# Per-tile hand-offs between load, split and matmul, a re-divided first tile, moved constant loads, and a tail pipelined by column halves

A Trainium2 kernel in raw Bass, reviewed for correctness before it was run.

## The reference

~~~python
import numpy as np
import jax
import jax.numpy as jnp
def _softmax(x, axis=-1):
    return jax.nn.softmax(x, axis=axis)
def _gelu(x):
    return jax.nn.gelu(x, approximate=True)
def _silu(x):
    return jax.nn.silu(x)
def _sigmoid(x):
    return jax.nn.sigmoid(x)
def _layernorm(x, axis=-1, eps=1e-05):
    m = jnp.mean(x, axis=axis, keepdims=True)
    v = jnp.var(x, axis=axis, keepdims=True)
    return (x - m) / jnp.sqrt(v + eps)
def _scatter_add(tgt, idx, src, axis=0):
    return tgt.at[idx].add(src)
def _segment_sum(src, seg, n):
    return jax.ops.segment_sum(src, seg, n)
kernel_name = 'mk_rec_standalone_d1_rec_r8_c98735'
def setup_inputs(seed: int=0):
    np.random.seed(seed)
    _w = jnp.asarray
    def _rec_inputs():
        import jax
        import jax.numpy as jnp
        _rk = jax.random.key(seed)
        r_white_features = jax.random.uniform(jax.random.fold_in(_rk, 1), (512, 5120), jnp.float32, 0.0, 1)
        r_black_features = jax.random.uniform(jax.random.fold_in(_rk, 2), (512, 5120), jnp.float32, 0.0, 1)
        return (r_white_features, r_black_features)
    r_white_features, r_black_features = _rec_inputs()
    def _L0_rec_setup():
        import jax, jax.numpy as jnp
        import numpy as np
        FEATURE_SIZE = 5120
        FIRST_HIDDEN = 512
        HALF = FIRST_HIDDEN // 2
        SECOND_HIDDEN = 32
        BATCH = 512
        def _clipped_relu(x):
            return jnp.clip(x, 0.0, 1.0)
        key = jax.random.key(seed)
        ks = jax.random.split(key, 10)
        inp = {'white_features': jax.random.uniform(ks[0], (BATCH, FEATURE_SIZE), dtype=jnp.float32), 'black_features': jax.random.uniform(ks[1], (BATCH, FEATURE_SIZE), dtype=jnp.float32), 'w_in': jax.random.normal(ks[2], (HALF, FEATURE_SIZE), dtype=jnp.float32) * 0.1, 'b_in': jnp.zeros((HALF,), dtype=jnp.float32), 'w_h1': jax.random.normal(ks[3], (SECOND_HIDDEN, FIRST_HIDDEN), dtype=jnp.float32) * 0.1, 'b_h1': jnp.zeros((SECOND_HIDDEN,), dtype=jnp.float32), 'w_h2': jax.random.normal(ks[4], (SECOND_HIDDEN, SECOND_HIDDEN), dtype=jnp.float32) * 0.1, 'b_h2': jnp.zeros((SECOND_HIDDEN,), dtype=jnp.float32), 'w_out': jax.random.normal(ks[5], (1, SECOND_HIDDEN), dtype=jnp.float32) * 0.1, 'b_out': jnp.zeros((1,), dtype=jnp.float32)}
        return inp
    _L0_rec_all = _L0_rec_setup()
    _L0_rec_in = {k: v for k, v in _L0_rec_all.items() if k in ('w_in', 'b_in', 'w_h1', 'b_h1', 'w_h2', 'b_h2', 'w_out', 'b_out')}
    del _L0_rec_all
    return {'r_white_features': r_white_features, 'r_black_features': r_black_features, 'L0_rec_w_in': _L0_rec_in['w_in'], 'L0_rec_b_in': _L0_rec_in['b_in'], 'L0_rec_w_h1': _L0_rec_in['w_h1'], 'L0_rec_b_h1': _L0_rec_in['b_h1'], 'L0_rec_w_h2': _L0_rec_in['w_h2'], 'L0_rec_b_h2': _L0_rec_in['b_h2'], 'L0_rec_w_out': _L0_rec_in['w_out'], 'L0_rec_b_out': _L0_rec_in['b_out']}
def reference(r_white_features, r_black_features, L0_rec_w_in, L0_rec_b_in, L0_rec_w_h1, L0_rec_b_h1, L0_rec_w_h2, L0_rec_b_h2, L0_rec_w_out, L0_rec_b_out):
    import jax
    import jax.numpy as jnp
    def _L0_rec_ref(white_features, black_features, w_in, b_in, w_h1, b_h1, w_h2, b_h2, w_out, b_out):
        import jax, jax.numpy as jnp
        import numpy as np
        FEATURE_SIZE = 5120
        FIRST_HIDDEN = 512
        HALF = FIRST_HIDDEN // 2
        SECOND_HIDDEN = 32
        BATCH = 512
        def _clipped_relu(x):
            return jnp.clip(x, 0.0, 1.0)
        out1 = white_features @ w_in.T + b_in
        out2 = black_features @ w_in.T + b_in
        x = _clipped_relu(jnp.concatenate([out1, out2], axis=1))
        x = _clipped_relu(x @ w_h1.T + b_h1)
        x = _clipped_relu(x @ w_h2.T + b_h2)
        return x @ w_out.T + b_out
    y = _L0_rec_ref(r_white_features, r_black_features, L0_rec_w_in, L0_rec_b_in, L0_rec_w_h1, L0_rec_b_h1, L0_rec_w_h2, L0_rec_b_h2, L0_rec_w_out, L0_rec_b_out)
    return y
_drawn_inputs = setup_inputs
def setup_inputs(seed=0):
    import zlib
    import numpy as np
    out = dict(_drawn_inputs(seed))
    spreads = {'L0_rec_b_in': (0.0, 0.1), 'L0_rec_b_h1': (0.0, 0.1), 'L0_rec_b_h2': (0.0, 0.1)}
    factors = {}
    for name, (base, spread) in spreads.items():
        noise = np.random.default_rng([zlib.crc32(name.encode()), seed]).standard_normal(out[name].shape)
        drawn = base * np.exp(spread * noise) if base else spread * noise
        out[name] = jnp.asarray(drawn.astype(out[name].dtype))
    for name, factor in factors.items():
        out[name] = (out[name] * factor).astype(out[name].dtype)
    return out
~~~

## The kernel before

This version passed the check below.

~~~python
from contextlib import ExitStack
import concourse.bass as bass
from concourse import mybir
F32 = mybir.dt.float32
F32R = mybir.dt.float32r
BF16 = mybir.dt.bfloat16
ALU = mybir.AluOpType
ACT = mybir.ActivationFunctionType
P = 128
TILES_PER_CHUNK = 2
SLOTS = 4
WARM_UP_MATMULS = 8
def build(nc, features, params, bias_rows, out):
    n_features, width = features.shape
    batch = out.shape[0]
    hidden = width - 2 * batch
    halves = hidden // P
    quarters = 4
    quarter = batch // quarters
    units = P // quarters
    assert quarter == P and batch == 512 and halves == 2
    TC = TILES_PER_CHUNK
    chunks = n_features // (P * TC)
    first_looped = 2
    last_chunks = 2
    looped = chunks - first_looped - last_chunks
    assert n_features == chunks * P * TC and looped % SLOTS == 0
    turns = looped // SLOTS
    W = slice(0, hidden)
    WHITE = slice(hidden, hidden + batch)
    BLACK = slice(hidden + batch, width)
    SIDES = (WHITE, BLACK)
    n_h1 = 2 * halves * units
    H2_AT, OUT_AT, B_IN_AT = n_h1, n_h1 + P, n_h1 + P + quarters
    n_params = B_IN_AT + halves
    assert params.shape[1] == n_params
    chunk_dram = features.rearrange("(c p t) n -> c p t n", p=P, t=TC)
    out_dram = out.rearrange("(j n) o -> j (n o)", j=quarters)
    with ExitStack() as ctx:
        def sb(name, shape, dt):
            return ctx.enter_context(nc.sbuf_tensor(name, shape, dt))
        def psum(name, shape):
            return ctx.enter_context(nc.psum_tensor(name, shape, F32))
        def sem(name):
            return ctx.enter_context(nc.semaphore(name))
        raw = [sb(f"raw{s}", [P, TC, width], F32) for s in range(SLOTS)]
        hi = [sb(f"hi{s}", [P, TC, width], F32R) for s in range(SLOTS)]
        lo = [sb(f"lo{s}", [P, TC, width], F32R) for s in range(SLOTS)]
        par = sb("par", [P, n_params], F32)
        rows = sb("rows", [1, bias_rows.shape[1]], F32)
        ones = sb("ones", [1, P], F32)
        zeros = sb("zeros", [P, batch], BF16)
        x_relu = sb("x_relu", [P, 4, batch], F32)
        x_act = sb("x_act", [P, 4, batch], F32)
        h1_act = sb("h1_act", [P, P], F32)
        h2_act = sb("h2_act", [P, P], F32)
        y = sb("y", [quarters, P], F32)
        x_acc = [psum(f"x_acc{b}", [P, batch]) for b in range(4)]
        h1_acc = psum("h1_acc", [P, 512])
        h2_acc = psum("h2_acc", [P, 512])
        y_acc = psum("y_acc", [P, 512])
        warm = psum("warm", [P, 512])
        slot_loaded = [sem(f"slot_loaded{s}") for s in range(SLOTS)]
        first_loaded = [sem(f"first_loaded{i}") for i in range(3)]
        params_loaded = sem("params_loaded")
        rows_loaded = sem("rows_loaded")
        constants_set = sem("constants_set")
        first_hi = sem("first_hi")
        first_w_hi = sem("first_w_hi")
        first_lo = sem("first_lo")
        hi_ready = sem("hi_ready")
        lo_ready = sem("lo_ready")
        chunks_used = sem("chunks_used")
        x_summed = sem("x_summed")
        x_relu_ready = sem("x_relu_ready")
        x_ready = sem("x_ready")
        h1_summed = sem("h1_summed")
        h1_ready = sem("h1_ready")
        h2_summed = sem("h2_summed")
        h2_ready = sem("h2_ready")
        y_summed = sem("y_summed")
        y_ready = sem("y_ready")
        y_stored = sem("y_stored")
        block = ctx.enter_context(nc.Block())
        @block.sync
        def _(sp):
            sp.dma_start(raw[0][:, 0, 0:BLACK.start], chunk_dram[0, :, 0, 0:BLACK.start]).then_inc(first_loaded[0], 16)
            sp.dma_start(raw[0][:, 0, BLACK], chunk_dram[0, :, 0, BLACK]).then_inc(first_loaded[1], 16)
            sp.dma_start(raw[0][:, 1, :], chunk_dram[0, :, 1, :]).then_inc(first_loaded[2], 16)
            for s in range(1, SLOTS):
                sp.dma_start(raw[s][:, :, :], chunk_dram[s]).then_inc(slot_loaded[s], 16)
            with sp.Fori(0, turns) as turn:
                for i in range(SLOTS):
                    c = turn * SLOTS + (SLOTS + i)
                    if i == 0:
                        sp.wait_ge(lo_ready, turn * SLOTS + 1)
                    else:
                        sp.wait_ge(lo_ready, turn * SLOTS + (i + 1))
                    sp.dma_start(raw[i][:, :, :], chunk_dram[c]).then_inc(slot_loaded[i], 16)
            sp.wait_ge(y_ready, 1)
            sp.dma_start(out_dram, y[:, :]).then_inc(y_stored, 16)
            sp.wait_ge(y_stored, 16)
        @block.gpsimd
        def _(pool):
            pool.memset(zeros[:, :], 0.0).then_inc(constants_set, 1)
            pool.memset(ones[:, :], 1.0).then_inc(constants_set, 1)
        @block.scalar
        def _(act):
            act.dma_start(rows[:, :], bias_rows).then_inc(rows_loaded, 16)
            act.dma_start(par[:, :], params).then_inc(params_loaded, 16)
            act.wait_ge(first_loaded[0], 16)
            act.activation(hi[0][:, 0, WHITE], raw[0][:, 0, WHITE], ACT.Copy).then_inc(first_hi, 1)
            act.wait_ge(first_loaded[1], 16)
            act.activation(hi[0][:, 0, BLACK], raw[0][:, 0, BLACK], ACT.Copy).then_inc(first_hi, 1)
            act.wait_ge(first_loaded[2], 16)
            act.activation(hi[0][:, 1, :], raw[0][:, 1, :], ACT.Copy).then_inc(hi_ready, 1)
            for s in range(1, SLOTS):
                act.wait_ge(slot_loaded[s], 16)
                act.activation(hi[s][:, :, :], raw[s][:, :, :], ACT.Copy).then_inc(hi_ready, 1)
            with act.Fori(0, turns) as turn:
                for i in range(SLOTS):
                    loads_before = 0 if i == 0 else 1
                    act.wait_ge(slot_loaded[i], turn * 16 + 16 * (loads_before + 1))
                    act.wait_ge(chunks_used, turn * SLOTS + (i + 1))
                    act.activation(hi[i][:, :, :], raw[i][:, :, :], ACT.Copy).then_inc(hi_ready, 1)
            act.wait_ge(params_loaded, 16)
            for b in range(4):
                act.wait_ge(x_summed, b + 1)
                for q in range(2):
                    cols = slice(q * batch // 2, (q + 1) * batch // 2)
                    act.activation(x_relu[:, b, cols], x_acc[b][:, cols], ACT.Relu,
                                   bias=par[:, B_IN_AT + b % 2:B_IN_AT + b % 2 + 1]).then_inc(x_relu_ready, 1)
        @block.vector
        def _(dve):
            def low_part(s, t, cols, signal):
                dve.tensor_tensor(lo[s][:, t, cols], raw[s][:, t, cols], hi[s][:, t, cols].bitcast(F32),
                                  ALU.subtract).then_inc(signal, 1)
            ALL = slice(0, width)
            TILES = slice(0, TC)
            dve.wait_ge(first_loaded[0], 16)
            dve.tensor_copy(hi[0][:, 0, W], raw[0][:, 0, W]).then_inc(first_w_hi, 1)
            dve.wait_ge(first_w_hi, 1)
            low_part(0, 0, W, first_lo)
            dve.wait_ge(first_hi, 1)
            low_part(0, 0, WHITE, first_lo)
            dve.wait_ge(first_hi, 2)
            low_part(0, 0, BLACK, first_lo)
            dve.wait_ge(hi_ready, 1)
            low_part(0, 1, ALL, lo_ready)
            for s in range(1, SLOTS):
                dve.wait_ge(hi_ready, s + 1)
                low_part(s, TILES, ALL, lo_ready)
            with dve.Fori(0, turns) as turn:
                for i in range(SLOTS):
                    dve.wait_ge(hi_ready, turn * SLOTS + (SLOTS + i + 1))
                    dve.wait_ge(chunks_used, turn * SLOTS + (i + 1))
                    low_part(i, TILES, ALL, lo_ready)
            for b in range(4):
                for q in range(2):
                    cols = slice(q * batch // 2, (q + 1) * batch // 2)
                    dve.wait_ge(x_relu_ready, 2 * b + q + 1)
                    dve.tensor_scalar(x_act[:, b, cols], x_relu[:, b, cols], 1.0, None, ALU.min).then_inc(x_ready, 1)
            dve.wait_ge(h1_summed, 1)
            dve.tensor_scalar(h1_act[:, :], h1_acc[:, 0:P], 0.0, 1.0, ALU.max, ALU.min).then_inc(h1_ready, 1)
            dve.wait_ge(h2_summed, 1)
            dve.tensor_scalar(h2_act[:, :], h2_acc[:, 0:P], 0.0, 1.0, ALU.max, ALU.min).then_inc(h2_ready, 1)
            dve.wait_ge(y_summed, 1)
            dve.tensor_copy(y[:, :], y_acc[0:quarters, 0:P]).then_inc(y_ready, 1)
        @block.tensor
        def _(pe):
            def product(b, w_part, x_part, s, t, start=False, stop=False):
                half = b % 2
                return pe.matmul(x_acc[b][:, :], w_part[s][:, t, half * P:(half + 1) * P],
                                 x_part[s][:, t, SIDES[b // 2]], start=start, stop=stop)
            def tile(s, t):
                for b in range(4):
                    product(b, hi, hi, s, t)
                for b in range(4):
                    product(b, hi, lo, s, t)
                for b in range(4):
                    last = product(b, lo, hi, s, t)
                return last
            pe.wait_ge(constants_set, 1)
            for _ in range(WARM_UP_MATMULS):
                pe.matmul(warm[:, :], zeros[:, 0:P], zeros[:, :], start=True, stop=True)
            pe.wait_ge(first_w_hi, 1)
            for side in range(2):
                pe.wait_ge(first_hi, side + 1)
                for half in range(halves):
                    product(2 * side + half, hi, hi, 0, 0, start=True)
            pe.wait_ge(first_lo, 1)
            for b in range(4):
                product(b, lo, hi, 0, 0)
            for side in range(2):
                pe.wait_ge(first_lo, side + 2)
                for half in range(halves):
                    product(2 * side + half, hi, lo, 0, 0)
            pe.wait_ge(hi_ready, 1)
            pe.wait_ge(lo_ready, 1)
            tile(0, 1).then_inc(chunks_used, 1)
            def chunk(s):
                for t in range(TC):
                    last = tile(s, t)
                return last
            pe.wait_ge(lo_ready, 2)
            chunk(1).then_inc(chunks_used, 1)
            with pe.Fori(0, turns) as turn:
                for i in range(SLOTS):
                    s = (first_looped + i) % SLOTS
                    pe.wait_ge(lo_ready, turn * SLOTS + (first_looped + i + 1))
                    chunk(s).then_inc(chunks_used, 1)
            def h1_products(b):
                for q in range(2):
                    pe.wait_ge(x_ready, 2 * b + q + 1)
                    for j in range(2 * q, 2 * q + 2):
                        last = pe.matmul(h1_acc[j * units:(j + 1) * units, 0:P], par[:, b * units:(b + 1) * units],
                                         x_act[:, b, j * quarter:(j + 1) * quarter],
                                         start=False, stop=(b == 3), skip_group_check=True)
                return last
            pe.wait_ge(lo_ready, chunks)
            for b in range(4):
                if b == 1:
                    pe.wait_ge(rows_loaded, 16)
                    pe.wait_ge(params_loaded, 16)
                    pe.wait_ge(constants_set, 2)
                    pe.matmul(h1_acc[:, 0:P], rows[:, 0:P], ones[:, :], start=True, stop=False, skip_group_check=True)
                    pe.matmul(h2_acc[:, 0:P], rows[:, P:2 * P], ones[:, :], start=True, stop=False)
                    pe.matmul(y_acc[0:quarters, 0:P], rows[:, 2 * P:2 * P + quarters], ones[:, :], start=True, stop=False)
                n = 0
                for c in range(chunks - last_chunks, chunks):
                    for t in range(TC):
                        for w_part, x_part in ((hi, hi), (hi, lo), (lo, hi)):
                            n += 1
                            last = product(b, w_part, x_part, c % SLOTS, t, stop=(n == 3 * TC * last_chunks))
                last.then_inc(x_summed, 1)
                if b >= 1:
                    h1_products(b - 1)
            h1_products(3).then_inc(h1_summed, 1)
            pe.wait_ge(h1_ready, 1)
            pe.matmul(h2_acc[:, 0:P], par[:, H2_AT:H2_AT + P], h1_act[:, :], start=False, stop=True).then_inc(h2_summed, 1)
            pe.wait_ge(h2_ready, 1)
            pe.matmul(y_acc[0:quarters, 0:P], par[:, OUT_AT:OUT_AT + quarters], h2_act[:, :],
                      start=False, stop=True).then_inc(y_summed, 1)
def kernel(r_white_features, r_black_features, L0_rec_w_in, L0_rec_b_in, L0_rec_w_h1, L0_rec_b_h1,
           L0_rec_w_h2, L0_rec_b_h2, L0_rec_w_out, L0_rec_b_out):
    import numpy as np
    import concourse.bacc as bacc
    from concourse.bass_utils import run_bass_kernel_spmd
    white, black, w_in = (np.asarray(a) for a in (r_white_features, r_black_features, L0_rec_w_in))
    w_h1, w_h2, w_out = (np.asarray(a) for a in (L0_rec_w_h1, L0_rec_w_h2, L0_rec_w_out))
    b_in, b_h1, b_h2, b_out = (np.asarray(a) for a in (L0_rec_b_in, L0_rec_b_h1, L0_rec_b_h2, L0_rec_b_out))
    batch = white.shape[0]
    units, joined = w_h1.shape
    quarters = P // units
    features = np.ascontiguousarray(np.concatenate([w_in.T, white.T, black.T], axis=1))
    h1_part = w_h1.T.reshape(joined // P, P, units).transpose(1, 0, 2).reshape(P, -1)
    h2_part = np.zeros((P, P), w_h2.dtype)
    out_part = np.zeros((P, quarters), w_out.dtype)
    for j in range(quarters):
        h2_part[j * units:(j + 1) * units, j * units:(j + 1) * units] = w_h2.T
        out_part[j * units:(j + 1) * units, j] = w_out[0]
    params = np.ascontiguousarray(np.concatenate([h1_part, h2_part, out_part, b_in.reshape(-1, P).T], axis=1))
    bias_rows = np.concatenate([np.tile(b_h1, quarters), np.tile(b_h2, quarters), np.tile(b_out, quarters)])[None]
    nc = bacc.Bacc("TRN2", target_bir_lowering=False, num_devices=1)
    arrays = {"features": features, "params": params, "bias_rows": bias_rows}
    ins = [nc.dram_tensor(n, a.shape, mybir.dt.from_np(a.dtype), kind="ExternalInput").ap() for n, a in arrays.items()]
    out = nc.dram_tensor("out", (batch, 1), F32, kind="ExternalOutput").ap()
    build(nc, *ins, out)
    result = run_bass_kernel_spmd(nc, [arrays], core_ids=[0])
    return result.results[0]["out"]
~~~

## The change

The change shortens start-up and tail of a three-pass hi/lo fp32r product. The first two chunks are loaded tile by tile, the first tile's rounding is shared between ScalarE and VectorE, and `hi_ready` and `lo_ready` now count tiles, so TensorE can begin a tile's hi×hi products before its low part exists. The small parameter loads move to the sync queue behind the first feature loads. At the end, the last tile's products are issued in two column halves, so that the bias and ReLU of the first half can start while TensorE finishes the second.

~~~diff
--- before.py
+++ after.py
@@ -8,8 +8,11 @@
 ACT = mybir.ActivationFunctionType
 P = 128
 TILES_PER_CHUNK = 2
 SLOTS = 4
+EARLY = 2
+FIRST_LOOPED = 2
+LAST_CHUNKS = 2
 WARM_UP_MATMULS = 8
 def build(nc, features, params, bias_rows, out):
     n_features, width = features.shape
     batch = out.shape[0]
@@ -20,17 +23,19 @@
     units = P // quarters
     assert quarter == P and batch == 512 and halves == 2
     TC = TILES_PER_CHUNK
     chunks = n_features // (P * TC)
-    first_looped = 2
-    last_chunks = 2
-    looped = chunks - first_looped - last_chunks
+    looped = chunks - FIRST_LOOPED - LAST_CHUNKS
     assert n_features == chunks * P * TC and looped % SLOTS == 0
     turns = looped // SLOTS
     W = slice(0, hidden)
     WHITE = slice(hidden, hidden + batch)
     BLACK = slice(hidden + batch, width)
+    ALL = slice(0, width)
     SIDES = (WHITE, BLACK)
+    WHITE_0 = slice(hidden, hidden + batch // 2)
+    WHITE_1 = slice(hidden + batch // 2, hidden + batch)
+    FIRST_PARTS = (W, WHITE, BLACK)
     n_h1 = 2 * halves * units
     H2_AT, OUT_AT, B_IN_AT = n_h1, n_h1 + P, n_h1 + P + quarters
     n_params = B_IN_AT + halves
     assert params.shape[1] == n_params
@@ -60,14 +65,16 @@
         h2_acc = psum("h2_acc", [P, 512])
         y_acc = psum("y_acc", [P, 512])
         warm = psum("warm", [P, 512])
         slot_loaded = [sem(f"slot_loaded{s}") for s in range(SLOTS)]
-        first_loaded = [sem(f"first_loaded{i}") for i in range(3)]
+        first_loaded = [sem(f"first_loaded{i}") for i in range(len(FIRST_PARTS))]
+        early_loaded = [sem(f"early_loaded{t}") for t in range(1, EARLY * TC)]
         params_loaded = sem("params_loaded")
         rows_loaded = sem("rows_loaded")
-        constants_set = sem("constants_set")
-        first_hi = sem("first_hi")
-        first_w_hi = sem("first_w_hi")
+        zeros_set = sem("zeros_set")
+        ones_set = sem("ones_set")
+        first_hi_act = sem("first_hi_act")
+        first_hi_dve = sem("first_hi_dve")
         first_lo = sem("first_lo")
         hi_ready = sem("hi_ready")
         lo_ready = sem("lo_ready")
         chunks_used = sem("chunks_used")
@@ -83,79 +90,80 @@
         y_stored = sem("y_stored")
         block = ctx.enter_context(nc.Block())
         @block.sync
         def _(sp):
-            sp.dma_start(raw[0][:, 0, 0:BLACK.start], chunk_dram[0, :, 0, 0:BLACK.start]).then_inc(first_loaded[0], 16)
-            sp.dma_start(raw[0][:, 0, BLACK], chunk_dram[0, :, 0, BLACK]).then_inc(first_loaded[1], 16)
-            sp.dma_start(raw[0][:, 1, :], chunk_dram[0, :, 1, :]).then_inc(first_loaded[2], 16)
-            for s in range(1, SLOTS):
+            for cols, loaded in zip(FIRST_PARTS, first_loaded):
+                sp.dma_start(raw[0][:, 0, cols], chunk_dram[0, :, 0, cols]).then_inc(loaded, 16)
+            for n in range(1, EARLY * TC):
+                c, t = divmod(n, TC)
+                sp.dma_start(raw[c][:, t, :], chunk_dram[c, :, t, :]).then_inc(early_loaded[n - 1], 16)
+            for s in range(EARLY, SLOTS):
                 sp.dma_start(raw[s][:, :, :], chunk_dram[s]).then_inc(slot_loaded[s], 16)
+            sp.dma_start(rows[:, :], bias_rows).then_inc(rows_loaded, 16)
+            sp.dma_start(par[:, :], params).then_inc(params_loaded, 16)
             with sp.Fori(0, turns) as turn:
                 for i in range(SLOTS):
-                    c = turn * SLOTS + (SLOTS + i)
-                    if i == 0:
-                        sp.wait_ge(lo_ready, turn * SLOTS + 1)
-                    else:
-                        sp.wait_ge(lo_ready, turn * SLOTS + (i + 1))
-                    sp.dma_start(raw[i][:, :, :], chunk_dram[c]).then_inc(slot_loaded[i], 16)
+                    sp.wait_ge(lo_ready, turn * (SLOTS * TC) + ((i + 1) * TC - 1))
+                    sp.dma_start(raw[i][:, :, :], chunk_dram[turn * SLOTS + (SLOTS + i)]).then_inc(slot_loaded[i], 16)
             sp.wait_ge(y_ready, 1)
             sp.dma_start(out_dram, y[:, :]).then_inc(y_stored, 16)
             sp.wait_ge(y_stored, 16)
         @block.gpsimd
         def _(pool):
-            pool.memset(zeros[:, :], 0.0).then_inc(constants_set, 1)
-            pool.memset(ones[:, :], 1.0).then_inc(constants_set, 1)
+            pool.memset(ones[:, :], 1.0).then_inc(ones_set, 1)
         @block.scalar
         def _(act):
-            act.dma_start(rows[:, :], bias_rows).then_inc(rows_loaded, 16)
-            act.dma_start(par[:, :], params).then_inc(params_loaded, 16)
-            act.wait_ge(first_loaded[0], 16)
-            act.activation(hi[0][:, 0, WHITE], raw[0][:, 0, WHITE], ACT.Copy).then_inc(first_hi, 1)
-            act.wait_ge(first_loaded[1], 16)
-            act.activation(hi[0][:, 0, BLACK], raw[0][:, 0, BLACK], ACT.Copy).then_inc(first_hi, 1)
-            act.wait_ge(first_loaded[2], 16)
-            act.activation(hi[0][:, 1, :], raw[0][:, 1, :], ACT.Copy).then_inc(hi_ready, 1)
-            for s in range(1, SLOTS):
-                act.wait_ge(slot_loaded[s], 16)
-                act.activation(hi[s][:, :, :], raw[s][:, :, :], ACT.Copy).then_inc(hi_ready, 1)
+            def high_part(s, t, cols, signal):
+                act.activation(hi[s][:, t, cols], raw[s][:, t, cols], ACT.Copy).then_inc(signal, 1)
+            for part, cols in ((1, WHITE_0), (2, BLACK)):
+                act.wait_ge(first_loaded[part], 16)
+                high_part(0, 0, cols, first_hi_act)
+            for n in range(1, SLOTS * TC):
+                s, t = divmod(n, TC)
+                if n < EARLY * TC:
+                    act.wait_ge(early_loaded[n - 1], 16)
+                elif t == 0:
+                    act.wait_ge(slot_loaded[s], 16)
+                high_part(s, t, ALL, hi_ready)
             with act.Fori(0, turns) as turn:
                 for i in range(SLOTS):
-                    loads_before = 0 if i == 0 else 1
-                    act.wait_ge(slot_loaded[i], turn * 16 + 16 * (loads_before + 1))
+                    whole_loads_before = 0 if i < EARLY else 1
+                    act.wait_ge(slot_loaded[i], turn * 16 + 16 * (whole_loads_before + 1))
                     act.wait_ge(chunks_used, turn * SLOTS + (i + 1))
-                    act.activation(hi[i][:, :, :], raw[i][:, :, :], ACT.Copy).then_inc(hi_ready, 1)
+                    for t in range(TC):
+                        high_part(i, t, ALL, hi_ready)
             act.wait_ge(params_loaded, 16)
             for b in range(4):
-                act.wait_ge(x_summed, b + 1)
-                for q in range(2):
+                for q in range(2):
+                    act.wait_ge(x_summed, 2 * b + q + 1)
                     cols = slice(q * batch // 2, (q + 1) * batch // 2)
                     act.activation(x_relu[:, b, cols], x_acc[b][:, cols], ACT.Relu,
                                    bias=par[:, B_IN_AT + b % 2:B_IN_AT + b % 2 + 1]).then_inc(x_relu_ready, 1)
         @block.vector
         def _(dve):
             def low_part(s, t, cols, signal):
                 dve.tensor_tensor(lo[s][:, t, cols], raw[s][:, t, cols], hi[s][:, t, cols].bitcast(F32),
                                   ALU.subtract).then_inc(signal, 1)
-            ALL = slice(0, width)
-            TILES = slice(0, TC)
-            dve.wait_ge(first_loaded[0], 16)
-            dve.tensor_copy(hi[0][:, 0, W], raw[0][:, 0, W]).then_inc(first_w_hi, 1)
-            dve.wait_ge(first_w_hi, 1)
+            dve.memset(zeros[:, :], 0.0).then_inc(zeros_set, 1)
+            for part, cols in ((0, W), (1, WHITE_1)):
+                dve.wait_ge(first_loaded[part], 16)
+                dve.tensor_copy(hi[0][:, 0, cols], raw[0][:, 0, cols]).then_inc(first_hi_dve, 1)
+            dve.wait_ge(first_hi_dve, 1)
             low_part(0, 0, W, first_lo)
-            dve.wait_ge(first_hi, 1)
+            dve.wait_ge(first_hi_dve, 2)
+            dve.wait_ge(first_hi_act, 1)
             low_part(0, 0, WHITE, first_lo)
-            dve.wait_ge(first_hi, 2)
+            dve.wait_ge(first_hi_act, 2)
             low_part(0, 0, BLACK, first_lo)
-            dve.wait_ge(hi_ready, 1)
-            low_part(0, 1, ALL, lo_ready)
-            for s in range(1, SLOTS):
-                dve.wait_ge(hi_ready, s + 1)
-                low_part(s, TILES, ALL, lo_ready)
+            for n in range(1, SLOTS * TC):
+                dve.wait_ge(hi_ready, n)
+                low_part(*divmod(n, TC), ALL, lo_ready)
             with dve.Fori(0, turns) as turn:
                 for i in range(SLOTS):
-                    dve.wait_ge(hi_ready, turn * SLOTS + (SLOTS + i + 1))
                     dve.wait_ge(chunks_used, turn * SLOTS + (i + 1))
-                    low_part(i, TILES, ALL, lo_ready)
+                    for t in range(TC):
+                        dve.wait_ge(hi_ready, turn * (SLOTS * TC) + ((SLOTS + i) * TC + t))
+                        low_part(i, t, ALL, lo_ready)
             for b in range(4):
                 for q in range(2):
                     cols = slice(q * batch // 2, (q + 1) * batch // 2)
                     dve.wait_ge(x_relu_ready, 2 * b + q + 1)
@@ -167,26 +175,27 @@
             dve.wait_ge(y_summed, 1)
             dve.tensor_copy(y[:, :], y_acc[0:quarters, 0:P]).then_inc(y_ready, 1)
         @block.tensor
         def _(pe):
-            def product(b, w_part, x_part, s, t, start=False, stop=False):
-                half = b % 2
-                return pe.matmul(x_acc[b][:, :], w_part[s][:, t, half * P:(half + 1) * P],
-                                 x_part[s][:, t, SIDES[b // 2]], start=start, stop=stop)
-            def tile(s, t):
+            def product(b, w_part, x_part, s, t, cols=slice(0, batch), start=False, stop=False):
+                side, half = divmod(b, halves)
+                x_cols = slice(SIDES[side].start + cols.start, SIDES[side].start + cols.stop)
+                return pe.matmul(x_acc[b][:, cols], w_part[s][:, t, half * P:(half + 1) * P],
+                                 x_part[s][:, t, x_cols], start=start, stop=stop)
+            def tile(s, t, lo_tile):
                 for b in range(4):
                     product(b, hi, hi, s, t)
-                for b in range(4):
-                    product(b, hi, lo, s, t)
-                for b in range(4):
-                    last = product(b, lo, hi, s, t)
+                pe.wait_ge(lo_ready, lo_tile)
+                for w_part, x_part in ((hi, lo), (lo, hi)):
+                    for b in range(4):
+                        last = product(b, w_part, x_part, s, t)
                 return last
-            pe.wait_ge(constants_set, 1)
+            pe.wait_ge(zeros_set, 1)
             for _ in range(WARM_UP_MATMULS):
                 pe.matmul(warm[:, :], zeros[:, 0:P], zeros[:, :], start=True, stop=True)
-            pe.wait_ge(first_w_hi, 1)
+            pe.wait_ge(first_hi_dve, 2)
             for side in range(2):
-                pe.wait_ge(first_hi, side + 1)
+                pe.wait_ge(first_hi_act, side + 1)
                 for half in range(halves):
                     product(2 * side + half, hi, hi, 0, 0, start=True)
             pe.wait_ge(first_lo, 1)
             for b in range(4):
@@ -194,46 +203,48 @@
             for side in range(2):
                 pe.wait_ge(first_lo, side + 2)
                 for half in range(halves):
                     product(2 * side + half, hi, lo, 0, 0)
-            pe.wait_ge(hi_ready, 1)
-            pe.wait_ge(lo_ready, 1)
-            tile(0, 1).then_inc(chunks_used, 1)
-            def chunk(s):
-                for t in range(TC):
-                    last = tile(s, t)
-                return last
-            pe.wait_ge(lo_ready, 2)
-            chunk(1).then_inc(chunks_used, 1)
+            for n in range(1, FIRST_LOOPED * TC):
+                s, t = divmod(n, TC)
+                pe.wait_ge(hi_ready, n)
+                last = tile(s, t, n)
+                if t == TC - 1:
+                    last.then_inc(chunks_used, 1)
             with pe.Fori(0, turns) as turn:
                 for i in range(SLOTS):
-                    s = (first_looped + i) % SLOTS
-                    pe.wait_ge(lo_ready, turn * SLOTS + (first_looped + i + 1))
-                    chunk(s).then_inc(chunks_used, 1)
+                    for t in range(TC):
+                        n = turn * (SLOTS * TC) + ((FIRST_LOOPED + i) * TC + t)
+                        pe.wait_ge(hi_ready, n)
+                        last = tile((FIRST_LOOPED + i) % SLOTS, t, n)
+                    last.then_inc(chunks_used, 1)
             def h1_products(b):
                 for q in range(2):
                     pe.wait_ge(x_ready, 2 * b + q + 1)
                     for j in range(2 * q, 2 * q + 2):
                         last = pe.matmul(h1_acc[j * units:(j + 1) * units, 0:P], par[:, b * units:(b + 1) * units],
                                          x_act[:, b, j * quarter:(j + 1) * quarter],
                                          start=False, stop=(b == 3), skip_group_check=True)
                 return last
-            pe.wait_ge(lo_ready, chunks)
+            pe.wait_ge(lo_ready, chunks * TC - 1)
             for b in range(4):
                 if b == 1:
                     pe.wait_ge(rows_loaded, 16)
                     pe.wait_ge(params_loaded, 16)
-                    pe.wait_ge(constants_set, 2)
+                    pe.wait_ge(ones_set, 1)
                     pe.matmul(h1_acc[:, 0:P], rows[:, 0:P], ones[:, :], start=True, stop=False, skip_group_check=True)
                     pe.matmul(h2_acc[:, 0:P], rows[:, P:2 * P], ones[:, :], start=True, stop=False)
                     pe.matmul(y_acc[0:quarters, 0:P], rows[:, 2 * P:2 * P + quarters], ones[:, :], start=True, stop=False)
-                n = 0
-                for c in range(chunks - last_chunks, chunks):
-                    for t in range(TC):
-                        for w_part, x_part in ((hi, hi), (hi, lo), (lo, hi)):
-                            n += 1
-                            last = product(b, w_part, x_part, c % SLOTS, t, stop=(n == 3 * TC * last_chunks))
-                last.then_inc(x_summed, 1)
+                tiles = [((chunks - LAST_CHUNKS) * TC + n) for n in range(LAST_CHUNKS * TC)]
+                for n in tiles[:-1]:
+                    for w_part, x_part in ((hi, hi), (hi, lo), (lo, hi)):
+                        product(b, w_part, x_part, n // TC % SLOTS, n % TC)
+                for q in range(2):
+                    cols = slice(q * batch // 2, (q + 1) * batch // 2)
+                    for w_part, x_part in ((hi, hi), (hi, lo), (lo, hi)):
+                        last = product(b, w_part, x_part, tiles[-1] // TC % SLOTS, tiles[-1] % TC, cols,
+                                       stop=(q == 1 and w_part is lo))
+                    last.then_inc(x_summed, 1)
                 if b >= 1:
                     h1_products(b - 1)
             h1_products(3).then_inc(h1_summed, 1)
             pe.wait_ge(h1_ready, 1)
~~~

## The check

The check is the build for the chip, then a run in the instruction-level simulator with its race detector on. The run must end, and the outputs must be finite and agree with the reference within bounds. The ways it can end:

A. it passes
B. a data race: two accesses to the same memory (SBUF, PSUM or DRAM) that nothing orders, a PSUM bank conflict among them
C. a semaphore race: a wait that different increments can meet, or an increment or clear that is not ordered with a wait and can change what the wait sees
D. deadlock or hang: instructions wait on each other for ever, whether the build finds the cycle, the simulator stops, or the run times out
E. NaN or inf turns up in an output or on the way
F. wrong values: finite, but they differ from the reference by more than the check allows
G. a read of memory that was never written or still holds another tile's data, or an access out of bounds
H. the build refuses the kernel: no space, an operand or instruction that the hardware rules do not allow, or a check of the builder such as low-precision accumulation
I. the chip stops the program with an error

## The review, before the run

Real numbers: `chunks` = 20, 40 tiles, `looped` = 16, `turns` = 4, `width` = 1280.

**Tile counters: safe.** Tile 0 uses `first_hi_*` and `first_lo`. Tile n ≥ 1 then brings `hi_ready` and `lo_ready` to exactly n, ending at 39.
- VectorE waits for `turn * (SLOTS * TC) + ((SLOTS + i) * TC + t)`, which is 8 for chunk 4 tile 0.
- TensorE waits for 4 at chunk 2 tile 0, and for `chunks * TC - 1` = 39 before the tail.

**Reuse of `raw`: safe.** SP waits for `turn * (SLOTS * TC) + ((i + 1) * TC - 1)`, i.e. 1, 3, 5, 7 in turn 0. That is the last tile of the chunk in the slot. VectorE reaches it only after ScalarE has read the same tile.

**Reuse of `hi` and `lo`: safe.** Both writers wait for `chunks_used >= turn * SLOTS + (i + 1)`. TensorE has by then passed the `lo_ready` wait for that chunk, so VectorE's reads of `hi` are finished too. There are 2 + 16 increments, and the largest wait is 16.

**Load semaphores: safe.** Slots 0 and 1 do not use `slot_loaded` for their first load, and `whole_loads_before = 0 if i < EARLY else 1` gives 16 for them and 32 for slots 2 and 3. A slot's next load is issued only after its previous one was waited for, so no two loads in flight share a semaphore.

**First tile: safe.** VectorE writes W and WHITE_1; ScalarE writes WHITE_0 and BLACK. TensorE waits for `first_hi_dve` 2 and `first_hi_act` 1, then 2. VectorE waits for both counters before the WHITE low part.

**Constants: safe.** `zeros_set`, `ones_set`, `rows_loaded` and `params_loaded` each have one producer, and every consumer waits.

**Deadlock: none found.** SP's first loop wait needs only `lo_ready` 1. ScalarE's needs `chunks_used` 1, which TensorE gives from chunk 0 alone.

**Numerics and indices: safe.** Each last-tile half receives all three products. `tiles[-1]` = 39 gives slot 3, tile 1, and `x_cols` shifts correctly into WHITE or BLACK.

**Tail PSUM: least trust.** `x_acc[b]` is `[P, batch]` fp32, 512 × 4 = 2048 bytes, exactly one bank over all four quadrants. In the tail, q = 0 writes columns 0–255 and `last.then_inc(x_summed, 1)` fires. TensorE goes straight on to three q = 1 matmuls into columns 256–511 of that bank.

ScalarE is released by `act.wait_ge(x_summed, 2 * b + q + 1)` and, with q = 0, reads `x_acc[b][:, cols]` from the same bank. TensorE waits for nothing from ScalarE between the halves. `x_relu_ready` goes only to VectorE, and `x_ready` is first awaited in `h1_products`, after the bank's writes.

So a ScalarE read and TensorE writes are unordered on one bank, for every b. The bytes are disjoint, but the Trainium skill's "PSUM — Partial Sum Buffer" page says disjoint columns of one bank × quadrant still collide, with wrong data and an error. The old code signalled `x_summed` once per b, after the whole bank was written, and TensorE then moved to another bank.

A byte-granular race check would miss this; a bank-granular one reports it at b = 0.

**Second doubt.** The half-width products continue a group started at full width, without `skip_group_check`. The first half is read without a stop of its own. The hardware permits such a synchronised read of a partial sum, but a group check could object.

Chances: A 14%, B 72%, C 2%, D 2%, E 1%, F 2%, G 1%, H 4%, I 2%.

Forecast: B

## The result

The version failed with a data race.

~~~text
PsumBankConflict: PSUM bank conflict (core 0): Activation READ(x_acc0) and the earlier PE WRITE(x_acc0) both use PSUM bank 0, partitions 0-31, and nothing orders them: the earlier instruction is PE instruction #455 and engine Activation is only synchronized with PE instructions through #452. Two engines may not access one 2048-byte PSUM bank within the same 32-partition quadrant at the same time, reads included and whether or not their bytes overlap (here partitions 0-127 on PE and 0-127 on Activation): the bank is one single-ported RAM per partition and the hardware does not arbitrate. On trn2 the NEFF runs to completion and NRT reports TRAINIUM_NC_ERROR_TYPE_PSUM_COLLISION (NRT_EXEC_COMPLETED_WITH_ERR, code 1004), a colliding read can return corrupted data and a colliding Activation or DVE write is mostly dropped; measured for every pairing of a PE write, an Activation read or write and a DVE read or write in one block, clean across quadrants and across banks. Order the two with a semaphore wait, or put them on different banks. (neuron-cc's scheduler fences such pairs, in a pass concourse does not run; Tile serializes the accesses to each PSUM bank.)
Prior Instruction I-521 :  PE Matmult out=[dt.float32@x_acc0_set+256:[[512, 128], [1, 256]]] in=[dt.float32r@hi3_set+1792:[[2560, 128], [1, 256]], dt.float32r@lo3_set+1280:[[2560, 128], [1, 128]]] start_tensor_calc=False stop_tensor_calc=True tile_size=(128, 128) tile_position=(0, 0)  update:S[x_summed]++1
Current Instruction I-178 : ACT Activation wait:S[x_summed]>=1 out=[dt.float32@x_relu_set:[[2048, 128], [1, 256]]] in=[dt.float32@x_acc0_set:[[512, 128], [1, 256]], dt.float32@par_set+260:[[262, 128], [1, 1]], 1, 0] func=ActivationFunctionType.Relu  update:S[x_relu_ready]++1
~~~

## The repair

A later version passed the same check. Against the failing version:

~~~diff
--- before.py
+++ after.py
@@ -133,8 +133,8 @@
                         high_part(i, t, ALL, hi_ready)
             act.wait_ge(params_loaded, 16)
             for b in range(4):
+                act.wait_ge(x_summed, b + 1)
                 for q in range(2):
-                    act.wait_ge(x_summed, 2 * b + q + 1)
                     cols = slice(q * batch // 2, (q + 1) * batch // 2)
                     act.activation(x_relu[:, b, cols], x_acc[b][:, cols], ACT.Relu,
                                    bias=par[:, B_IN_AT + b % 2:B_IN_AT + b % 2 + 1]).then_inc(x_relu_ready, 1)
@@ -176,11 +176,10 @@
             dve.tensor_copy(y[:, :], y_acc[0:quarters, 0:P]).then_inc(y_ready, 1)
         @block.tensor
         def _(pe):
-            def product(b, w_part, x_part, s, t, cols=slice(0, batch), start=False, stop=False):
+            def product(b, w_part, x_part, s, t, start=False, stop=False):
                 side, half = divmod(b, halves)
-                x_cols = slice(SIDES[side].start + cols.start, SIDES[side].start + cols.stop)
-                return pe.matmul(x_acc[b][:, cols], w_part[s][:, t, half * P:(half + 1) * P],
-                                 x_part[s][:, t, x_cols], start=start, stop=stop)
+                return pe.matmul(x_acc[b][:, :], w_part[s][:, t, half * P:(half + 1) * P],
+                                 x_part[s][:, t, SIDES[side]], start=start, stop=stop)
             def tile(s, t, lo_tile):
                 for b in range(4):
                     product(b, hi, hi, s, t)
@@ -235,15 +234,11 @@
                     pe.matmul(h2_acc[:, 0:P], rows[:, P:2 * P], ones[:, :], start=True, stop=False)
                     pe.matmul(y_acc[0:quarters, 0:P], rows[:, 2 * P:2 * P + quarters], ones[:, :], start=True, stop=False)
                 tiles = [((chunks - LAST_CHUNKS) * TC + n) for n in range(LAST_CHUNKS * TC)]
-                for n in tiles[:-1]:
+                for n in tiles:
                     for w_part, x_part in ((hi, hi), (hi, lo), (lo, hi)):
-                        product(b, w_part, x_part, n // TC % SLOTS, n % TC)
-                for q in range(2):
-                    cols = slice(q * batch // 2, (q + 1) * batch // 2)
-                    for w_part, x_part in ((hi, hi), (hi, lo), (lo, hi)):
-                        last = product(b, w_part, x_part, tiles[-1] // TC % SLOTS, tiles[-1] % TC, cols,
-                                       stop=(q == 1 and w_part is lo))
-                    last.then_inc(x_summed, 1)
+                        last = product(b, w_part, x_part, n // TC % SLOTS, n % TC,
+                                       stop=(n == tiles[-1] and w_part is lo))
+                last.then_inc(x_summed, 1)
                 if b >= 1:
                     h1_products(b - 1)
             h1_products(3).then_inc(h1_summed, 1)
~~~

## Which parts matter

Each of these was run through the same check:

- only the part of the repair at lines 136 to 137 (from `for q in range(2):`) of the failing version: failed with a data race, as before
- only the part of the repair at lines 238 to 246 (from `for n in tiles[:-1]:`) of the failing version: deadlocked ("DeadlockException: Deadlock detected! / simulate(): machine quiescent with 53 timeline(s) still parked — deadlock: /   core 0 I-114: parked on SemWait { wait: SyncWait { sync_type: semaphore, id: 128, ant_name: Some("y_ready"), wait_mode: sem_ge_imm, wait_value: Some(1), wait_reg: None }, receive_overhead_ns: 0 }")
- the repair without its part at lines 136 to 137 (from `for q in range(2):`) of the failing version: deadlocked ("DeadlockException: Deadlock detected! / simulate(): machine quiescent with 53 timeline(s) still parked — deadlock: /   core 0 I-114: parked on SemWait { wait: SyncWait { sync_type: semaphore, id: 128, ant_name: Some("y_ready"), wait_mode: sem_ge_imm, wait_value: Some(1), wait_reg: None }, receive_overhead_ns: 0 }")
- the repair without its part at lines 179 to 183 (from `def product(b, w_part, x_part, s, t, cols=slice(0, batch), start=False`) of the failing version: passed the check

## Why

**The fault.** The tail splits the last tile's products into two column halves and signals after each half, but both halves lie in one PSUM bank. `x_acc[b]` is `[P, batch]` in fp32. That is 512 × 4 = 2048 bytes, one whole bank, on all 128 partitions. These lines release ScalarE half-way through the bank's last writes:

- TensorE, inside `for q in range(2):`, runs `last.then_inc(x_summed, 1)`.
- ScalarE runs `act.wait_ge(x_summed, 2 * b + q + 1)` and then reads `x_acc[b][:, cols]`.

**Order of events at b = 0.** TensorE issues three matmuls into columns 0–255, and the third raises `x_summed` to 1. It goes straight on to three more matmuls into columns 256–511. No wait stands between the halves.

ScalarE's wait at b = 0, q = 0 is for 2·0 + 0 + 1 = 1. It therefore starts its ReLU on columns 0–255 while those three matmuls are unordered with it.

**The message agrees.** The reader is printed with `wait:S[x_summed]>=1`. The writer is printed with output `x_acc0_set+256` and `stop_tensor_calc=True`. Its moving operand is at `hi3_set+1792`, which is 1280 (tile 1) + 256 (hidden) + 256 (second half of white). Its weights come from `lo3_set`. That is the (lo, hi) product of q = 1, the last of the three.

ScalarE is synchronized through #452 and the writer is #455. The gap of three matches the three q = 1 matmuls.

The bytes are disjoint, and the data in columns 0–255 is complete when read. The conflict is over the bank alone. The same lines repeat for b = 1 to 3; the run stopped at the first.

**What removes it.** Two parts of the repair work as a pair.

- Lines 238–246 drop the column split, so `x_summed` rises once per b, on the last matmul into that bank.
- Lines 136–137 move the wait out of the q loop and make it `b + 1`.

Every TensorE write to bank b then precedes ScalarE's first read of it, and TensorE's later work goes to other banks. This is a cure. It gives up overlap within a bank but keeps overlap between banks.

**Why neither part is enough alone.** With only lines 136–137, TensorE still signals twice per b. The wait for 1 is still met after the first half, and the run raced as before.

With only lines 238–246, there are four increments while ScalarE waits for up to eight. In TensorE's code order at b = 2, it raises `x_summed` to 3 and then enters `h1_products(1)`, whose second wait is `x_ready` 4. The increment to 4 comes later, at b = 3.

`x_ready` 4 needs `x_relu_ready` 4, which ScalarE gives at b = 1, q = 1, after its wait for `x_summed` 4. So TensorE waits on VectorE, VectorE on ScalarE, and ScalarE on TensorE. The run deadlocked; its printed line shows only the parked wait on `y_ready`, and the cycle is counted from the code.

**What is unrelated.** The change to `product` at lines 179–183 is tidying. The repair without it passed, because `cols` defaults to the full width.

**Not settled.** The message does not say why #455 is named rather than the two matmuls before it. It is also not shown whether the half-width split would pass with the halves in separate banks. The kernel already declares eight one-bank PSUM tensors, so giving each of the eight halves a bank of its own would not fit beside the other accumulators (not run).

## On a chip

Yes, it can do harm: the Trainium skill's "PSUM — Partial Sum Buffer" page reports that a TensorE write against a ScalarE read on one bank × quadrant raises `PSUM_COLLISION` (status 1004) even at disjoint columns, and the colliding read mostly gets wrong data. The tool message agrees on the conflict and the status, and says that a colliding read can return corrupted data. Whether the ReLU and the three second-half matmuls would overlap in time on a given execute is not shown.

## The review in hindsight

The review was right, in letter and in cause. The deciding step was to size the buffer against the bank, "512 × 4 = 2048 bytes, exactly one bank over all four quadrants", and then ask what TensorE does after the first signal: "TensorE waits for nothing from ScalarE between the halves". It also checked that `x_relu_ready` and `x_ready` could not supply the missing order, and it predicted the report at b = 0, where it came.

Its second doubt, about a group check on the half-width products, drew no complaint before the race was reported. The run says nothing of it beyond that point. No real flaw shows in the parts listed as safe; of them the repair changes only the last-tile halves and `x_cols` under numerics, and it passes.

## What to carry to other kernels

When a hand-off out of PSUM is made finer, measure the new pieces against the 2048-byte bank and the 32-partition quadrant, not against bytes. If the producer keeps writing the same bank and quadrant after its early signal, with no wait for the reader, the consumer's read is a conflict even at disjoint columns. Check that the signal comes after the last write to the bank, or that the pieces lie in different banks, and that any later write to a bank waits for its reader. When the number of increments per trip changes, change the waits with it: here one side alone gave a race and the other a deadlock.
